# A change to a kernel

A Trainium2 kernel in raw Bass. Each change is traced through the code before it is run; then its result is given, and at the end why.

## The inputs

The reference program's inputs, by name, type and shape:

~~~text
x: float32 [32, 128, 128]
itok_B_0_2: int32 [32]
itok_B_0_7: int32 [32]
L0_cond_w1_nr: float32 [128, 128]
L0_cond_b1_nr: float32 [128]
L0_cond_w2_nr: float32 [128, 128]
L0_cond_b2_nr: float32 [128]
L0_cond_w1_tsr: float32 [128, 128]
L0_cond_b1_tsr: float32 [128]
L0_cond_w2_tsr: float32 [128, 128]
L0_cond_b2_tsr: float32 [128]
L0_cond_w1_sr: float32 [128, 256]
L0_cond_b1_sr: float32 [256]
L0_cond_w2_sr: float32 [256, 128]
L0_cond_b2_sr: float32 [128]
L0_cond_w3_sr: float32 [128, 128]
L0_cond_b3_sr: float32 [128]
L0_cond_gamma: float32 [128]
L0_cond_beta: float32 [128]
L1_cond_Wi: float32 [8, 128, 512]
L1_cond_bi: float32 [8, 512]
L1_cond_Wo: float32 [8, 512, 128]
L1_cond_bo: float32 [8, 128]
L1_cond_gamma: float32 [8, 128]
L1_cond_beta: float32 [8, 128]
~~~

## The kernel

This version passes the check below.

~~~python
from contextlib import ExitStack
import concourse.bass as bass
from concourse import mybir
P = 128
G = 4
ALU = mybir.AluOpType
ACT = mybir.ActivationFunctionType
F32 = mybir.dt.float32
I32 = mybir.dt.int32
EPS0 = 1e-5
EPS1 = 1e-12
def conditional_then_expert_layers(nc, x, indices, w0, rows0, cols0_dram, wi, wo, b_hid_dram, rows1, out):
    N, S, H = x.shape
    _, E, I = wi.shape
    NG = N // G
    KI = I // P
    BR = 4
    SR = 2
    LEAD = 3
    SLOTS = 8
    ALONE = N - G
    assert S == P and H == P and I == 4 * P and NG == 8
    assert w0.shape == (H, 9 * H) and rows0.shape == (5 * H,) and rows1.shape == (3 * E * H,)
    with ExitStack() as ctx:
        def sb(name, shape, dt=F32):
            return ctx.enter_context(nc.sbuf_tensor(name, shape, dt))
        def psum(name, shape):
            return ctx.enter_context(nc.psum_tensor(name, shape, F32))
        def sem(name):
            return ctx.enter_context(nc.semaphore(name))
        ident = sb("ident", [P, P])
        raw_idx = sb("raw_idx", [1, 2, N], I32)
        idx_tmp = sb("idx_tmp", [1, 2, N], I32)
        branch = sb("branch", [1, N], I32)
        expert_of = sb("expert_of", [1, N], I32)
        first_of = sb("first_of", [1, 3 * G], I32)
        tok = sb("tok", [P, N, H])
        n_tok = sb("n_tok", [P, 2, G, H])
        x1T = sb("x1T", [P, N, S])
        w_in = sb("w_in", [P, 4, H])
        w_first = sb("w_first", [P, 3, G, H])
        w_last = sb("w_last", [P, BR, H])
        w_mid = sb("w_mid", [P, 2, H])
        gb0_row = sb("gb0_row", [P, 2, H])
        cols0 = sb("cols0", [P, 7])
        SR_LO, SR_HI, MID, GAMMA, BETA = range(2, 7)
        b_fin = sb("b_fin", [P, BR])
        b_last = sb("b_last", [P, BR, H])
        w_hid = sb("w_hid", [P, SLOTS, I])
        wo_sb = sb("wo_sb", [P, E, KI, H])
        wo_early = sb("wo_early", [P, G, KI, H])
        b_hid = sb("b_hid", [P, E, KI])
        bo_row = sb("bo_row", [P, E, H])
        g1_row = sb("g1_row", [P, E, H])
        be1_row = sb("be1_row", [P, E, H])
        xT = sb("xT", [P, 2, G, S])
        h_lo = sb("h_lo", [P, 2, G, S])
        h_hi = sb("h_hi", [P, 2, G, S])
        h_fin = sb("h_fin", [P, 2, G, S])
        hidT = sb("hidT", [P, 2, KI, S])
        stats0 = sb("stats0", [P, G, 6])
        mv0 = sb("mv0", [P, 2, G, 2])
        var0 = sb("var0", [P, 2, G])
        rstd0 = sb("rstd0", [P, 2, G])
        stats1 = sb("stats1", [P, 2, 6])
        mv1 = sb("mv1", [P, 2, 2, 2])
        var1 = sb("var1", [P, 2, 2])
        rstd1 = sb("rstd1", [P, 2, 2])
        eps0 = sb("eps0", [P, G])
        eps1 = sb("eps1", [P, 2])
        gelu_fetched = sb("gelu_fetched", [P, 1])
        minus_half = sb("minus_half", [P, G])
        p_t = psum("p_t", [P, G, S])
        p_lo = psum("p_lo", [P, G, S])
        p_hi = psum("p_hi", [P, G, S])
        p_last = psum("p_last", [P, G, H])
        p_hid = [psum(f"p_hid{k}", [P, G, S]) for k in range(2)]
        p_out = [psum(f"p_out{k}", [P, G, H]) for k in range(2)]
        at_xT = [p_t, p_hid[0], p_t, p_out[1]] + [p_t] * (NG - 4)
        at_xT_0b = p_hid[1]
        at_lo = [p_lo, p_out[0]] + [p_lo] * (NG - 2)
        at_hi = [p_hi, p_out[1]] + [p_hi] * (NG - 2)
        at_last_0b = p_hid[1]
        at_end = [bank[:, 0, :] for bank in (p_out[0], p_lo, p_hi, p_last)]
        idx_loaded = sem("idx_loaded")
        x0_loaded = [sem(f"x0_loaded{k}") for k in range(2)]
        x_loaded = [None] + [sem(f"x_loaded{k}") for k in range(1, NG)]
        w_in_loaded = sem("w_in_loaded")
        w_hi_loaded = sem("w_hi_loaded")
        w_mid_loaded = sem("w_mid_loaded")
        w_last_loaded = sem("w_last_loaded")
        w_first_loaded = [sem(f"w_first_loaded{k}") for k in range(3)]
        w_hid_loaded = [sem(f"w_hid_loaded{k}") for k in range(SLOTS)]
        cols0_loaded = sem("cols0_loaded")
        b_last_loaded = sem("b_last_loaded")
        gb0_loaded = sem("gb0_loaded")
        b_hid_loaded = sem("b_hid_loaded")
        wo_loaded = sem("wo_loaded")
        wo_early_loaded = [sem(f"wo_early_loaded{k}") for k in range(G)]
        bo_loaded = sem("bo_loaded")
        rows_loaded = sem("rows_loaded")
        zeroed = sem("zeroed")
        ident_made = sem("ident_made")
        idx_step = sem("idx_step")
        idx_ready = sem("idx_ready")
        b_fin_ready = sem("b_fin_ready")
        w_first_copied = sem("w_first_copied")
        xT_done = sem("xT_done")
        xT_copied = sem("xT_copied")
        xT_copied_by_dve = sem("xT_copied_by_dve")
        first_done = sem("first_done")
        hi_done = sem("hi_done")
        lo_ready = sem("lo_ready")
        hi_ready = sem("hi_ready")
        mid_passed = sem("mid_passed")
        fin_ready = sem("fin_ready")
        last_done = sem("last_done")
        xb_ready = sem("xb_ready")
        y_ready = sem("y_ready")
        stats0_ready = sem("stats0_ready")
        mv0_ready = sem("mv0_ready")
        var0_ready = sem("var0_ready")
        rstd0_ready = sem("rstd0_ready")
        n_ready = sem("n_ready")
        residual_ready = sem("residual_ready")
        x1T_done = sem("x1T_done")
        x1T_copied = sem("x1T_copied")
        bo_ready = sem("bo_ready")
        biased = sem("biased")
        hid_done = sem("hid_done")
        hidT_ready = sem("hidT_ready")
        o_done = sem("o_done")
        r_ready = sem("r_ready")
        stats1_ready = sem("stats1_ready")
        mv1_ready = sem("mv1_ready")
        var1_ready = sem("var1_ready")
        var1_alone_ready = sem("var1_alone_ready")
        rstd1_ready = sem("rstd1_ready")
        centred = sem("centred")
        y1_ready = sem("y1_ready")
        scaled_by_act = sem("scaled_by_act")
        y1_by_pool = sem("y1_by_pool")
        stored = sem("stored")
        registers = {}
        def load_values(eng, name, src, first, count, top):
            for k in range(count):
                if f"{name}{k}" not in registers:
                    registers[f"{name}{k}"] = eng.alloc_register(f"{name}{k}")
            regs = [registers[f"{name}{k}"] for k in range(count)]
            eng.load(regs, src[0:1, first:first + count])
            return regs, [eng.snap(r, min_val=0, max_val=top) for r in regs]
        block = ctx.enter_context(nc.Block())
        def row(ap, first, n):
            return ap[first:first + n].rearrange("(a n) -> a n", a=1).broadcast_to([P, n])
        def flat(t):
            return t.rearrange("p a h -> p (a h)")
        def group(t, n):
            return t[:, n * G:(n + 1) * G, :]
        ZEROED = 6
        @block.sync
        def _(sp):
            def token_major(first, count):
                return x[first:first + count].rearrange("n s h -> s n h")
            def load_x(n):
                sp.dma_start(group(tok, n), token_major(n * G, G)).then_inc(x_loaded[n], 16)
            def load_w_first(n):
                _, br = load_values(sp, "sp_br", branch, n * G, G, BR - 1)
                if n >= 3:
                    sp.wait_ge(first_done, n - 2)
                for j in range(G):
                    sp.dma_start(w_first[:, n % 3, j, :], w0[:, bass.ds(br[j] * H, H)]).then_inc(w_first_loaded[n % 3], 16)
            def load_w_hid(first, count):
                _, ex = load_values(sp, "sp_ex", expert_of, first, count, E - 1)
                for j in range(count):
                    i = first + j
                    if i >= SLOTS:
                        sp.wait_ge(hid_done, i - SLOTS + 1)
                    sp.dma_start(w_hid[:, i % SLOTS, :], flat(wi[:, bass.ds(ex[j], 1), :])).then_inc(w_hid_loaded[i % SLOTS], 16)
                return ex
            def load_wo_early(first, ex):
                for j, e in enumerate(ex):
                    sp.dma_start(wo_early[:, first + j:first + j + 1], wo[:, bass.ds(e, 1)]).then_inc(wo_early_loaded[first + j], 16)
            def store(first, count, ready=None):
                sp.wait_ge(y1_ready, ready or first + count)
                sp.dma_start(out[first:first + count].rearrange("n s h -> s n h"), tok[:, first:first + count, :]).then_inc(stored, 16)
            for k in range(2):
                sp.dma_start(tok[:, 2 * k:2 * k + 2, :], token_major(2 * k, 2)).then_inc(x0_loaded[k], 16)
            load_x(1)
            sp.dma_start(flat(b_last[:, 0:3, :]), row(rows0, 0, 3 * H)).then_inc(b_last_loaded, 16)
            sp.dma_start(flat(w_mid[:]), w0[:, 7 * H:9 * H]).then_inc(w_mid_loaded, 16)
            load_x(2)
            sp.dma_start(flat(w_last[:, 0:3, :]), w0[:, 4 * H:7 * H]).then_inc(w_last_loaded, 16)
            sp.wait_ge(idx_ready, 1)
            ex = load_w_hid(0, 2)
            sp.dma_start(b_hid[:], b_hid_dram).then_inc(b_hid_loaded, 16)
            load_x(3)
            sp.dma_start(flat(gb0_row[:]), row(rows0, 3 * H, 2 * H)).then_inc(gb0_loaded, 16)
            sp.dma_start(flat(bo_row[:]), row(rows1, 0, E * H)).then_inc(bo_loaded, 16)
            load_wo_early(0, ex)
            ex = load_w_hid(2, 2)
            load_wo_early(2, ex)
            load_w_first(3)
            for k, t in enumerate((g1_row, be1_row)):
                sp.dma_start(flat(t[:]), row(rows1, (k + 1) * E * H, E * H)).then_inc(rows_loaded, 16)
            load_x(4)
            load_w_hid(4, 2)
            sp.dma_start(wo_sb[:], wo).then_inc(wo_loaded, 16)
            load_w_hid(6, 2)
            load_w_first(4)
            load_x(5)
            load_w_first(5)
            load_x(6)
            load_x(7)
            for g in range(NG):
                if g + 6 < NG:
                    load_w_first(g + 6)
                if g + 2 < NG:
                    load_w_hid((g + 2) * G, G)
                if 1 <= g < NG - 1:
                    store((g - 1) * G, G)
            store((NG - 2) * G, G)
            sp.wait_ge(y1_by_pool, 1)
            store(N - 4, 2, N - 3)
            store(N - 2, 1, N - 2)
            store(N - 1, 1, N - 1)
            sp.wait_ge(stored, 16 * (NG - 1 + 3))
        @block.gpsimd
        def _(pool):
            nc.gpsimd.memset(ident[:], 0.0).then_inc(zeroed, 1)
            pool.wait_ge(zeroed, 1)
            nc.gpsimd.affine_select(out=ident[:], in_=ident[:], compare_op=ALU.not_equal, fill=1.0, base=0,
                                    pattern=[[-1, P]], channel_multiplier=1).then_inc(ident_made, 1)
            nc.gpsimd.memset(eps0[:], EPS0).then_inc(zeroed, 1)
            nc.gpsimd.memset(b_last[:, 3, :], 0.0).then_inc(zeroed, 1)
            nc.gpsimd.memset(w_last[:, 3, :], 0.0).then_inc(zeroed, 1)
            nc.gpsimd.memset(minus_half[:], -0.5).then_inc(zeroed, 1)
            nc.gpsimd.memset(eps1[:], EPS1).then_inc(zeroed, 1)
            pool.wait_ge(zeroed, ZEROED)
            def add_last_bias(n):
                _, br = load_values(pool, "pool_br", branch, n * G, G, BR - 1)
                pool.wait_ge(xT_done, 2 * n + 2)
                for j in range(G):
                    at = tok[:, n * G + j:n * G + j + 1, :]
                    nc.gpsimd.tensor_tensor(out=at, in0=at, in1=b_last[:, bass.ds(br[j], 1), :], op=ALU.add).then_inc(xb_ready, 1)
            def invert_deviation0(n):
                par = n % 2
                pool.wait_ge(mv0_ready, n * G + G)
                nc.gpsimd.tensor_tensor(out=var0[:, par, :], in0=mv0[:, par, :, 1], in1=eps0[:], op=ALU.add).then_inc(var0_ready, 2)
                pool.wait_ge(var0_ready, 2 * n + 2)
                nc.gpsimd.tensor_tensor(out=rstd0[:, par, :], in0=var0[:, par, :], in1=minus_half[:], op=ALU.pow).then_inc(rstd0_ready, 2)
            def invert_deviation0_of_pair(p):
                js = slice(2 * p, 2 * p + 2)
                pool.wait_ge(mv0_ready, 2 * p + 2)
                nc.gpsimd.tensor_tensor(out=var0[:, 0, js], in0=mv0[:, 0, js, 1], in1=eps0[:, js], op=ALU.add).then_inc(var0_ready, 1)
                pool.wait_ge(var0_ready, p + 1)
                nc.gpsimd.tensor_tensor(out=rstd0[:, 0, js], in0=var0[:, 0, js], in1=minus_half[:, js], op=ALU.pow).then_inc(rstd0_ready, 1)
            def residual(n):
                pool.wait_ge(n_ready, n * G + G)
                nc.gpsimd.tensor_tensor(out=group(tok, n), in0=n_tok[:, n % 2],
                                        in1=gb0_row[:, 0:1, :].broadcast_to([P, G, H]), op=ALU.mult).then_inc(residual_ready, 1)
            def add_bo(n):
                _, ex = load_values(pool, "pool_ex", expert_of, n * G, G, E - 1)
                pool.wait_ge(residual_ready, n + 1)
                for j in range(G):
                    at = tok[:, n * G + j:n * G + j + 1, :]
                    nc.gpsimd.tensor_tensor(out=at, in0=at, in1=bo_row[:, bass.ds(ex[j], 1), :], op=ALU.add).then_inc(biased, 1)
            def invert_deviation1(u):
                par = u % 2
                if u > 1:
                    pool.wait_ge(y1_ready, 2 * u - 2)
                pool.wait_ge(mv1_ready, 2 * u + 2)
                nc.gpsimd.tensor_tensor(out=var1[:, par, :], in0=mv1[:, par, :, 1], in1=eps1[:], op=ALU.add).then_inc(var1_ready, 2)
                pool.wait_ge(var1_ready, 2 * u + 2)
                nc.gpsimd.tensor_tensor(out=rstd1[:, par, :], in0=var1[:, par, :], in1=minus_half[:, 0:2], op=ALU.pow).then_inc(rstd1_ready, 2)
            def invert_deviation1_alone(i):
                j = i % 2
                par = i // 2 % 2
                if j == 0:
                    pool.wait_ge(y1_ready, i - 2)
                pool.wait_ge(var1_alone_ready, i - ALONE + 1)
                nc.gpsimd.tensor_tensor(out=rstd1[:, par, j:j + 1], in0=var1[:, par, j:j + 1], in1=minus_half[:, 0:1], op=ALU.pow).then_inc(rstd1_ready, 1)
            pool.wait_ge(idx_ready, 1)
            pool.wait_ge(b_last_loaded, 16)
            add_last_bias(0)
            add_last_bias(1)
            add_last_bias(2)
            invert_deviation0_of_pair(0)
            invert_deviation0_of_pair(1)
            pool.wait_ge(gb0_loaded, 16)
            residual(0)
            invert_deviation0(1)
            pool.wait_ge(bo_ready, 1)
            add_bo(0)
            add_last_bias(3)
            residual(1)
            invert_deviation1(0)
            invert_deviation0(2)
            add_bo(1)
            residual(2)
            for g in range(NG - 1):
                n = g + LEAD
                if n + 1 < NG:
                    add_last_bias(n + 1)
                if n < NG:
                    invert_deviation0(n)
                invert_deviation1(2 * g + 1)
                if n - 1 < NG:
                    add_bo(n - 1)
                if n < NG:
                    residual(n)
                if g < NG - 2:
                    invert_deviation1(2 * g + 2)
            invert_deviation1_alone(ALONE)
            invert_deviation1_alone(ALONE + 1)
            _, ex = load_values(pool, "pool_ex", expert_of, ALONE, G, E - 1)
            at = tok[:, ALONE + 1:ALONE + 2, :]
            pool.wait_ge(scaled_by_act, 1)
            nc.gpsimd.tensor_tensor(out=at, in0=at, in1=be1_row[:, bass.ds(ex[1], 1), :], op=ALU.add).then_inc(y1_by_pool, 1)
            invert_deviation1_alone(N - 2)
            invert_deviation1_alone(N - 1)
        @block.tensor
        def _(pe):
            def transpose_x0(p):
                pe.wait_ge(x0_loaded[p], 16)
                for j in (2 * p, 2 * p + 1):
                    mm = nc.tensor.transpose((at_xT_0b if p else at_xT[0])[:, j, :], tok[:, j, :], ident[:])
                mm.then_inc(xT_done, 1)
            def transpose_x(n, seqs=range(G), after_mid=False):
                if seqs[0] == 0:
                    pe.wait_ge(x_loaded[n], 16)
                for j in seqs:
                    mm = nc.tensor.transpose(at_xT[n][:, j, :], tok[:, n * G + j, :], ident[:])
                    if after_mid and j == seqs[0]:
                        mm.then_inc(mid_passed, 1)
                if seqs[-1] == G - 1:
                    mm.then_inc(xT_done, 2)
            def first_product(n):
                if n in (2, 3):
                    pe.wait_ge(xT_copied_by_dve, n - 1)
                elif n > 0:
                    pe.wait_ge(xT_copied, 4 if n == 1 else 2 * n - 2)
                if n >= 3:
                    pe.wait_ge(w_first_loaded[n % 3], 16 * G * (n // 3))
                for j in range(G):
                    if n == 0 and j % 2 == 0:
                        pe.wait_ge(xT_copied, j // 2 + 1)
                    if n < 3:
                        pe.wait_ge(w_first_copied, n * G + j + 1)
                    mm = nc.tensor.matmul(at_lo[n][:, j, :], w_first[:, n % 3, j, :], xT[:, n % 2, j, :], start=True, stop=True)
                mm.then_inc(first_done, 1)
            def high_product(n):
                if n == 0:
                    pe.wait_ge(w_hi_loaded, 16)
                if n >= 2:
                    pe.wait_ge(hi_ready, n if n > 2 else 1)
                nc.tensor.matmul(flat(at_hi[n][:]), w_in[:, 3, :], flat(xT[:, n % 2]), start=True, stop=True).then_inc(hi_done, 1)
            def load_tile_experts(g):
                return load_values(pe, f"pe_ex{g % 2}_", expert_of, g * G, G, E - 1)[1]
            def load_branches(n):
                return load_values(pe, f"pe_br{n % 3}_", branch, n * G, G, BR - 1)
            def mid_product(n, c):
                pe.wait_ge(lo_ready, n + 1)
                pe.wait_ge(hi_ready, n + 1)
                for j in range(G):
                    with pe.If_eq(c[j], SR):
                        nc.tensor.matmul(at_lo[n][:, j, :], w_mid[:, 0, :], h_lo[:, n % 2, j, :], start=True, stop=False)
                        nc.tensor.matmul(at_lo[n][:, j, :], w_mid[:, 1, :], h_hi[:, n % 2, j, :], start=False, stop=True)
            def high_and_middle_around(n, j, c, between):
                at = at_lo[n][:, j, :]
                done = 4 + G * (n - 4) + j
                with pe.If_eq(c[j], SR):
                    pe.wait_ge(hi_ready, done)
                    nc.tensor.matmul(p_hi[:, j, :], w_in[:, 3, :], xT[:, n % 2, j, :], start=True, stop=True).then_inc(hi_done, 1)
                    between(False)
                    pe.wait_ge(lo_ready, n + 1)
                    pe.wait_ge(hi_ready, done + 1)
                    nc.tensor.matmul(at, w_mid[:, 0, :], h_lo[:, n % 2, j, :], start=True, stop=False)
                    nc.tensor.matmul(at, w_mid[:, 1, :], h_hi[:, n % 2, j, :], start=False, stop=True)
                with pe.Else():
                    between(True)
            def last_product(n, br):
                if n == 1:
                    pe.wait_ge(y_ready, 1)
                elif n >= 2:
                    pe.wait_ge(y_ready, 2 * n)
                for j in range(G):
                    pe.wait_ge(fin_ready, n * G + j + 1)
                    mm = nc.tensor.matmul((at_last_0b if n == 0 and j >= 2 else p_last)[:, j, :], h_fin[:, n % 2, j, :],
                                          flat(w_last[:, bass.ds(br[j], 1), :]), start=True, stop=True)
                    if n == 0 and j % 2 == 1:
                        mm.then_inc(last_done, 1)
                if n > 0:
                    mm.then_inc(last_done, 2)
            def transpose_n0(p):
                pe.wait_ge(n_ready, 2 * p + 2)
                for j in (2 * p, 2 * p + 1):
                    mm = nc.tensor.transpose(p_t[:, j, :], n_tok[:, 0, j, :], ident[:])
                mm.then_inc(x1T_done, 1)
            def transpose_n(n):
                pe.wait_ge(n_ready, n * G + G)
                for j in range(G):
                    mm = nc.tensor.transpose(p_t[:, j, :], n_tok[:, n % 2, j, :], ident[:])
                mm.then_inc(x1T_done, 2)
            def hidden(i, after_mid=False, for_hi=False):
                pe.wait_ge(w_hid_loaded[i % SLOTS], 16 * (i // SLOTS) + 16)
                pe.wait_ge(x1T_copied, 1 if i < 2 else 2 * (i // G) + 2)
                if i == 1:
                    pe.wait_ge(y_ready, 2)
                if i >= 2:
                    pe.wait_ge(hidT_ready, KI * (i - 1))
                for k in range(KI):
                    mm = nc.tensor.matmul(p_hid[i % 2][:, k, :], w_hid[:, i % SLOTS, k * P:(k + 1) * P], x1T[:, i, :],
                                          start=True, stop=True)
                    if k == 0 and after_mid:
                        mm.then_inc(mid_passed, 1)
                    if k == 0 and for_hi:
                        mm.then_inc(hi_done, 1)
                mm.then_inc(hid_done, 1)
            def output(i, e, after_mid=False, for_hi=False):
                out_at = at_end[i - ALONE] if i >= ALONE else p_out[i // 2 % 2][:, i % 2, :]
                if i < G:
                    pe.wait_ge(wo_early_loaded[i], 16)
                elif i == G:
                    pe.wait_ge(wo_loaded, 16)
                if i % 2 == 0 and i >= 4:
                    pe.wait_ge(r_ready, i // 2 - 1)
                if i == N - 1:
                    pe.wait_ge(biased, N)
                    nc.tensor.matmul(out_at, ident[:], tok[:, i, :], start=True, stop=False)
                for k in range(KI):
                    if k % 2 == 0:
                        pe.wait_ge(hidT_ready, KI * i + k + 2)
                    second = wo_early[:, i, k, :] if i < G else flat(wo_sb[:, bass.ds(e, 1), k, :])
                    mm = nc.tensor.matmul(out_at, hidT[:, i % 2, k, :], second, start=(k == 0 and i < N - 1), stop=(k == KI - 1))
                    if k == 0 and after_mid:
                        mm.then_inc(mid_passed, 1)
                    if k == 0 and for_hi:
                        mm.then_inc(hi_done, 1)
                mm.then_inc(o_done, 1)
            def keep_warm(count):
                for _ in range(count):
                    nc.tensor.transpose(p_last[:, 0, :], ident[:], ident[:])
            pe.wait_ge(ident_made, 1)
            keep_warm(12)
            transpose_x0(0)
            pe.wait_ge(idx_ready, 1)
            c0, br0 = load_branches(0)
            transpose_x0(1)
            c1, br1 = load_branches(1)
            transpose_x(1)
            pe.wait_ge(w_in_loaded, 16)
            first_product(0)
            high_product(0)
            first_product(1)
            transpose_x(2, range(0, 2))
            pe.wait_ge(w_mid_loaded, 16)
            mid_product(0, c0)
            transpose_x(2, range(2, 4), after_mid=True)
            high_product(1)
            pe.wait_ge(w_last_loaded, 16)
            pe.wait_ge(zeroed, ZEROED)
            last_product(0, br0)
            first_product(2)
            c2, br2 = load_branches(2)
            high_product(2)
            mid_product(1, c1)
            transpose_x(3, after_mid=True)
            transpose_n0(0)
            last_product(1, br1)
            hidden(0)
            transpose_n0(1)
            hidden(1)
            mid_product(2, c2)
            output(0, None, after_mid=True)
            c3, br3 = load_branches(3)
            hidden(2)
            output(1, None)
            last_product(2, br2)
            hidden(3)
            transpose_n(1)
            first_product(3)
            high_product(3)
            output(2, None)
            pe.wait_ge(x1T_copied, 4)
            transpose_x(4)
            mid_product(3, c3)
            hidden(4, after_mid=True)
            output(3, None)
            next_ex = load_tile_experts(1)
            next_branches = load_branches(4)
            last_product(3, br3)
            pe.wait_ge(xT_copied, 6)
            transpose_n(2)
            for g in range(1, NG):
                n = g + LEAD
                i = g * G
                ex, (c, br) = next_ex, next_branches
                if n < NG:
                    first_product(n)
                    hidden(i + 1)
                    high_and_middle_around(n, 0, c, lambda alone: output(i, ex[0], for_hi=alone))
                    high_and_middle_around(n, 1, c, lambda alone: hidden(i + 2, for_hi=alone))
                    if n + 1 < NG:
                        pe.wait_ge(x1T_copied, 2 * n - 2)
                        transpose_x(n + 1)
                    high_and_middle_around(n, 2, c, lambda alone: output(i + 1, ex[1], for_hi=alone))
                    if n + 1 < NG:
                        pe.wait_ge(xT_copied, 2 * n)
                    else:
                        pe.wait_ge(x1T_copied, 2 * n - 2)
                    transpose_n(n - 1)
                    high_and_middle_around(n, 3, c, lambda alone: hidden(i + 3, for_hi=alone))
                    output(i + 2, ex[2], after_mid=True)
                    hidden(i + G)
                    next_ex = load_tile_experts(g + 1)
                    if n + 1 < NG:
                        next_branches = load_branches(n + 1)
                    last_product(n, br)
                else:
                    hidden(i + 1)
                    output(i, ex[0])
                    hidden(i + 2)
                    output(i + 1, ex[1])
                    if n == NG + 1:
                        pe.wait_ge(x1T_copied, 2 * NG - 2)
                        transpose_n(NG - 1)
                    hidden(i + 3)
                    output(i + 2, ex[2])
                    if i + G < N:
                        hidden(i + G)
                        next_ex = load_tile_experts(g + 1)
                output(i + 3, ex[3])
        @block.scalar
        def _(act):
            act.dma_start(flat(raw_idx[:]), indices.rearrange("(a b) n -> a (b n)", a=1)).then_inc(idx_loaded, 16)
            act.dma_start(flat(w_in[:, 0:3, :]), w0[:, 0:3 * H]).then_inc(w_in_loaded, 16)
            act.dma_start(w_in[:, 3, :], w0[:, 3 * H:4 * H]).then_inc(w_hi_loaded, 16)
            act.dma_start(cols0[:], cols0_dram).then_inc(cols0_loaded, 16)
            act.wait_ge(zeroed, 2)
            nc.scalar.activation(gelu_fetched[:], eps0[:, 0:1], ACT.Gelu)
            def copy_xT0(p):
                act.wait_ge(xT_done, p + 1)
                js = slice(2 * p, 2 * p + 2)
                nc.scalar.copy(xT[:, 0, js], (at_xT_0b if p else at_xT[0])[:, js]).then_inc(xT_copied, 1)
            def copy_xT(n):
                act.wait_ge(xT_done, 2 * n + 2)
                nc.scalar.copy(xT[:, n % 2], at_xT[n][:]).then_inc(xT_copied, 2)
            def gelu_lo(n):
                act.wait_ge(first_done, n + 1)
                nc.scalar.activation(h_lo[:, n % 2], at_lo[n][:], ACT.Gelu, bias=cols0[:, SR_LO:SR_LO + 1]).then_inc(lo_ready, 1)
            def gelu_hi(n):
                act.wait_ge(hi_done, n + 1)
                nc.scalar.activation(h_hi[:, n % 2], at_hi[n][:], ACT.Gelu, bias=cols0[:, SR_HI:SR_HI + 1]).then_inc(hi_ready, 1)
            def gelu_hi_of(n, j):
                act.wait_ge(hi_done, 4 + G * (n - 4) + j + 1)
                nc.scalar.activation(h_hi[:, n % 2, j, :], p_hi[:, j, :], ACT.Gelu, bias=cols0[:, SR_HI:SR_HI + 1]).then_inc(hi_ready, 1)
            def gelu_fin(n):
                _, br = load_values(act, "act_br", branch, n * G, G, BR - 1)
                act.wait_ge(mid_passed, n + 1)
                if n >= 2:
                    act.wait_ge(last_done, 2 * n - 2)
                for j in range(G):
                    nc.scalar.activation(h_fin[:, n % 2, j, :], at_lo[n][:, j, :], ACT.Gelu,
                                         bias=b_fin[:, bass.ds(br[j], 1)]).then_inc(fin_ready, 1)
            def copy_x1T0(p):
                act.wait_ge(x1T_done, p + 1)
                js = slice(2 * p, 2 * p + 2)
                nc.scalar.activation(x1T[:, js, :], p_t[:, js, :], ACT.Identity, bias=cols0[:, BETA:BETA + 1],
                                     scale=cols0[:, GAMMA:GAMMA + 1]).then_inc(x1T_copied, 1)
            def copy_x1T(n):
                act.wait_ge(x1T_done, 2 * n + 2)
                nc.scalar.activation(group(x1T, n), p_t[:], ACT.Identity, bias=cols0[:, BETA:BETA + 1],
                                     scale=cols0[:, GAMMA:GAMMA + 1]).then_inc(x1T_copied, 2)
            def gelu_hidden(i, e):
                act.wait_ge(hid_done, i + 1)
                for k in range(KI):
                    nc.scalar.activation(hidT[:, i % 2, k, :], p_hid[i % 2][:, k, :], ACT.Gelu,
                                         bias=b_hid[:, bass.ds(e, 1), k]).then_inc(hidT_ready, 1)
            copy_xT0(0)
            copy_xT0(1)
            copy_xT(1)
            act.wait_ge(cols0_loaded, 16)
            gelu_lo(0)
            gelu_hi(0)
            act.wait_ge(idx_ready, 1)
            act.wait_ge(b_fin_ready, 2)
            gelu_fin(0)
            gelu_lo(1)
            gelu_hi(1)
            gelu_lo(2)
            gelu_hi(2)
            gelu_fin(1)
            copy_x1T0(0)
            act.wait_ge(b_hid_loaded, 16)
            _, ex = load_values(act, "act_ex", expert_of, 0, G, E - 1)
            gelu_hidden(0, ex[0])
            copy_x1T0(1)
            gelu_hidden(1, ex[1])
            gelu_fin(2)
            gelu_hidden(2, ex[2])
            copy_x1T(1)
            gelu_lo(3)
            gelu_hi(3)
            gelu_hidden(3, ex[3])
            copy_xT(4)
            _, ex = load_values(act, "act_ex", expert_of, G, G, E - 1)
            gelu_fin(3)
            gelu_hidden(4, ex[0])
            copy_x1T(2)
            for g in range(1, NG):
                n = g + LEAD
                i = g * G
                if n < NG:
                    gelu_lo(n)
                    gelu_hi_of(n, 0)
                    gelu_hidden(i + 1, ex[1])
                    gelu_hi_of(n, 1)
                    if n + 1 < NG:
                        copy_xT(n + 1)
                    gelu_hi_of(n, 2)
                    gelu_hidden(i + 2, ex[2])
                    gelu_hi_of(n, 3)
                    copy_x1T(n - 1)
                    gelu_fin(n)
                    gelu_hidden(i + 3, ex[3])
                else:
                    gelu_hidden(i + 1, ex[1])
                    gelu_hidden(i + 2, ex[2])
                    if n == NG + 1:
                        copy_x1T(NG - 1)
                    gelu_hidden(i + 3, ex[3])
                if i + G < N:
                    _, ex = load_values(act, "act_ex", expert_of, i + G, G, E - 1)
                    gelu_hidden(i + G, ex[0])
            act.wait_ge(rstd1_ready, ALONE + 2)
            act.wait_ge(centred, ALONE + 2)
            nc.scalar.activation(tok[:, ALONE + 1, :], tok[:, ALONE + 1, :], ACT.Identity, scale=rstd1[:, 0, 1:2]).then_inc(scaled_by_act, 1)
        @block.vector
        def _(dve):
            dve.wait_ge(idx_loaded, 16)
            nc.vector.tensor_scalar(idx_tmp[:, 0, :], raw_idx[:, 0, :], 0, 8, ALU.is_lt, ALU.mult).then_inc(idx_step, 1)
            nc.vector.tensor_scalar(idx_tmp[:, 1, :], raw_idx[:, 1, :], 0, E, ALU.is_lt, ALU.mult).then_inc(idx_step, 1)
            dve.wait_ge(idx_step, 2)
            nc.vector.tensor_tensor(branch[:], raw_idx[:, 0, :], idx_tmp[:, 0, :], ALU.max).then_inc(idx_step, 1)
            nc.vector.tensor_tensor(expert_of[:], raw_idx[:, 1, :], idx_tmp[:, 1, :], ALU.add).then_inc(idx_step, 1)
            dve.wait_ge(idx_step, 4)
            nc.vector.tensor_scalar(branch[:], branch[:], 3, None, ALU.min).then_inc(idx_step, 1)
            nc.vector.tensor_scalar(expert_of[:], expert_of[:], 0, E - 1, ALU.max, ALU.min).then_inc(idx_step, 1)
            dve.wait_ge(idx_step, 6)
            nc.vector.nop().then_inc(idx_ready, 1)
            nc.vector.tensor_scalar(first_of[:], branch[:, 0:3 * G], SR, None, ALU.min).then_inc(idx_step, 1)
            dve.wait_ge(idx_step, 7)
            def copy_w_first(n):
                _, br = load_values(dve, "dve_br", first_of, n * G, G, SR)
                for j in range(G):
                    nc.vector.tensor_copy(w_first[:, n, j:j + 1, :], w_in[:, bass.ds(br[j], 1), :]).then_inc(w_first_copied, 1)
            def copy_xT(n):
                dve.wait_ge(xT_done, 2 * n + 2)
                dve.wait_ge(hi_done, n - 1)
                nc.vector.tensor_copy(xT[:, n % 2], at_xT[n][:]).then_inc(xT_copied_by_dve, 1)
            def add_branch0(p):
                js = slice(2 * p, 2 * p + 2)
                dve.wait_ge(last_done, p + 1)
                dve.wait_ge(xb_ready, 2 * p + 2)
                nc.vector.tensor_tensor(tok[:, js, :], (at_last_0b if p else p_last)[:, js, :], tok[:, js, :], ALU.add).then_inc(y_ready, 1)
            def measure0(p):
                dve.wait_ge(y_ready, p + 1)
                for j in (2 * p, 2 * p + 1):
                    nc.vector.bn_stats(stats0[:, j, :], tok[:, j, :]).then_inc(stats0_ready, 1)
                dve.wait_ge(stats0_ready, 2 * p + 2)
                for j in (2 * p, 2 * p + 1):
                    nc.vector.bn_aggr(mv0[:, 0, j, :], stats0[:, j, :]).then_inc(mv0_ready, 1)
            def norm0_of_pair(p):
                dve.wait_ge(rstd0_ready, p + 1)
                for j in (2 * p, 2 * p + 1):
                    nc.vector.tensor_scalar(n_tok[:, 0, j, :], tok[:, j, :], mv0[:, 0, j, 0:1], rstd0[:, 0, j:j + 1],
                                            ALU.subtract, ALU.mult).then_inc(n_ready, 1)
            def add_branch(n):
                dve.wait_ge(last_done, 2 * n + 2)
                dve.wait_ge(xb_ready, n * G + G)
                nc.vector.tensor_tensor(group(tok, n), p_last[:], group(tok, n), ALU.add).then_inc(y_ready, 2)
            def take_stats0(n):
                dve.wait_ge(y_ready, 2 * n + 2)
                for j in range(G):
                    nc.vector.bn_stats(stats0[:, j, :], tok[:, n * G + j, :]).then_inc(stats0_ready, 1)
            def gather_stats0(n):
                dve.wait_ge(stats0_ready, n * G + G)
                for j in range(G):
                    nc.vector.bn_aggr(mv0[:, n % 2, j, :], stats0[:, j, :]).then_inc(mv0_ready, 1)
            def norm0(n):
                par = n % 2
                if n >= 2:
                    dve.wait_ge(x1T_done, 2 * n - 2)
                    dve.wait_ge(residual_ready, n - 1)
                dve.wait_ge(rstd0_ready, 2 * n + 2)
                for j in range(G):
                    nc.vector.tensor_scalar(n_tok[:, par, j, :], tok[:, n * G + j, :], mv0[:, par, j, 0:1], rstd0[:, par, j:j + 1],
                                            ALU.subtract, ALU.mult).then_inc(n_ready, 1)
            def add_expert(u):
                pair = tok[:, 2 * u:2 * u + 2, :]
                dve.wait_ge(o_done, 2 * u + 2)
                dve.wait_ge(biased, 2 * u + 2)
                nc.vector.tensor_tensor(pair, p_out[u % 2][:, 0:2, :], pair, ALU.add).then_inc(r_ready, 1)
            def take_stats1(u):
                dve.wait_ge(r_ready, u + 1)
                for j in range(2):
                    nc.vector.bn_stats(stats1[:, j, :], tok[:, 2 * u + j, :]).then_inc(stats1_ready, 1)
            def gather_stats1(u):
                dve.wait_ge(stats1_ready, 2 * u + 2)
                for j in range(2):
                    nc.vector.bn_aggr(mv1[:, u % 2, j, :], stats1[:, j, :]).then_inc(mv1_ready, 1)
            def centre(i, e, source=None):
                at = tok[:, i:i + 1, :]
                nc.vector.scalar_tensor_tensor(out=at, in0=at if source is None else source, scalar=mv1[:, i // 2 % 2, i % 2, 0:1], in1=g1_row[:, bass.ds(e, 1), :],
                                               op0=ALU.subtract, op1=ALU.mult).then_inc(centred, 1)
            def scale(i, e):
                at = tok[:, i:i + 1, :]
                dve.wait_ge(rstd1_ready, i + 1)
                dve.wait_ge(centred, i + 1)
                nc.vector.scalar_tensor_tensor(out=at, in0=at, scalar=rstd1[:, i // 2 % 2, i % 2:i % 2 + 1],
                                               in1=be1_row[:, bass.ds(e, 1), :], op0=ALU.mult, op1=ALU.add).then_inc(y1_ready, 1)
            def load_experts(g):
                return load_values(dve, f"dve_ex{g % 3}_", expert_of, g * G, G, E - 1)[1]
            def finish_pair(u, ex):
                dve.wait_ge(mv1_ready, 2 * u + 2)
                for j in range(2):
                    centre(2 * u + j, ex[2 * u % G + j])
                for j in range(2):
                    scale(2 * u + j, ex[2 * u % G + j])
            dve.wait_ge(w_in_loaded, 16)
            copy_w_first(0)
            copy_w_first(1)
            dve.wait_ge(cols0_loaded, 16)
            nc.vector.tensor_copy(b_fin[:, 0:2], cols0[:, 0:2]).then_inc(b_fin_ready, 1)
            nc.vector.tensor_copy(b_fin[:, 2:4], cols0[:, MID:MID + 2]).then_inc(b_fin_ready, 1)
            copy_w_first(2)
            copy_xT(2)
            add_branch0(0)
            measure0(0)
            add_branch0(1)
            measure0(1)
            norm0_of_pair(0)
            norm0_of_pair(1)
            add_branch(1)
            take_stats0(1)
            gather_stats0(1)
            copy_xT(3)
            dve.wait_ge(gb0_loaded, 16)
            dve.wait_ge(bo_loaded, 16)
            nc.vector.tensor_tensor(bo_row[:], bo_row[:], gb0_row[:, 1:2, :].broadcast_to([P, E, H]), ALU.add).then_inc(bo_ready, 1)
            norm0(1)
            add_expert(0)
            take_stats1(0)
            gather_stats1(0)
            add_branch(2)
            take_stats0(2)
            gather_stats0(2)
            ex = load_experts(0)
            dve.wait_ge(rows_loaded, 32)
            norm0(2)
            for g in range(NG - 2):
                n = g + LEAD
                ex_next = load_experts(g + 1)
                if n < NG:
                    add_branch(n)
                    take_stats0(n)
                add_expert(2 * g + 1)
                if n < NG:
                    gather_stats0(n)
                take_stats1(2 * g + 1)
                gather_stats1(2 * g + 1)
                finish_pair(2 * g, ex)
                if n < NG:
                    norm0(n)
                if g == NG - 3:
                    ex_end = load_experts(NG - 1)
                add_expert(2 * g + 2)
                take_stats1(2 * g + 2)
                gather_stats1(2 * g + 2)
                finish_pair(2 * g + 1, ex)
                ex = ex_next
            def add_expert_alone(i):
                dve.wait_ge(o_done, i + 1)
                dve.wait_ge(biased, i + 1)
                nc.vector.tensor_tensor(tok[:, i, :], at_end[i - ALONE], tok[:, i, :], ALU.add).then_inc(r_ready, 1)
                dve.wait_ge(r_ready, ALONE // 2 + i - ALONE + 1)
            def measure1_alone(i, at):
                par, j = i // 2 % 2, i % 2
                nc.vector.bn_stats(stats1[:, j, :], at).then_inc(stats1_ready, 1)
                dve.wait_ge(stats1_ready, i + 1)
                nc.vector.bn_aggr(mv1[:, par, j, :], stats1[:, j, :]).then_inc(mv1_ready, 1)
                dve.wait_ge(mv1_ready, i + 1)
                nc.vector.tensor_scalar(var1[:, par, j:j + 1], mv1[:, par, j, 1:2], EPS1, None, ALU.add).then_inc(var1_alone_ready, 1)
            finish_pair(ALONE // 2 - 2, ex)
            add_expert(ALONE // 2 - 1)
            take_stats1(ALONE // 2 - 1)
            gather_stats1(ALONE // 2 - 1)
            dve.wait_ge(mv1_ready, ALONE)
            for j in range(2):
                centre(ALONE - 2 + j, ex[2 + j])
            add_expert_alone(ALONE)
            measure1_alone(ALONE, tok[:, ALONE, :])
            for j in range(2):
                scale(ALONE - 2 + j, ex[2 + j])
            add_expert_alone(ALONE + 1)
            measure1_alone(ALONE + 1, tok[:, ALONE + 1, :])
            centre(ALONE, ex_end[0])
            scale(ALONE, ex_end[0])
            centre(ALONE + 1, ex_end[1])
            add_expert_alone(N - 2)
            measure1_alone(N - 2, tok[:, N - 2, :])
            centre(N - 2, ex_end[2])
            dve.wait_ge(o_done, N)
            measure1_alone(N - 1, at_end[3])
            centre(N - 1, ex_end[3], p_last[:, 0:1, :])
            scale(N - 2, ex_end[2])
            scale(N - 1, ex_end[3])
def kernel(**inputs):
    import numpy as _np
    import concourse.bacc as _bacc
    from concourse import mybir as _mybir
    from concourse.bass_utils import run_bass_kernel_spmd as _run
    a0 = {k[len("L0_cond_"):]: _np.asarray(v) for k, v in inputs.items() if k.startswith("L0_cond_")}
    a1 = {k[len("L1_cond_"):]: _np.asarray(v) for k, v in inputs.items() if k.startswith("L1_cond_")}
    h = a0["w1_nr"].shape[0]
    laid_out = {
        "x": _np.asarray(inputs["x"]),
        "indices": _np.stack([_np.asarray(inputs["itok_B_0_2"]), _np.asarray(inputs["itok_B_0_7"])]),
        "w0": _np.concatenate([a0["w1_nr"], a0["w1_tsr"], a0["w1_sr"], a0["w2_nr"], a0["w2_tsr"], a0["w3_sr"],
                               a0["w2_sr"][:h], a0["w2_sr"][h:]], axis=1),
        "rows0": _np.concatenate([a0["b2_nr"], a0["b2_tsr"], a0["b3_sr"], a0["gamma"], a0["beta"]]),
        "cols0": _np.stack([a0["b1_nr"], a0["b1_tsr"], a0["b1_sr"][:h], a0["b1_sr"][h:], a0["b2_sr"],
                            a0["gamma"], a0["beta"]], axis=1),
        "wi": a1["Wi"].transpose(1, 0, 2),
        "wo": a1["Wo"].reshape(a1["Wo"].shape[0], -1, h, h).transpose(2, 0, 1, 3),
        "b_hid": a1["bi"].reshape(-1, a1["bi"].shape[1] // h, h).transpose(2, 0, 1),
        "rows1": _np.concatenate([a1["bo"].ravel(), a1["gamma"].ravel(), a1["beta"].ravel()]),
    }
    nc = _bacc.Bacc("TRN2", target_bir_lowering=False, num_devices=1)
    arrays, args = {}, []
    for name, a in laid_out.items():
        a = _np.ascontiguousarray(a)
        arrays[f"in_{name}_dram"] = a
        args.append(nc.dram_tensor(f"in_{name}_dram", a.shape, _mybir.dt.from_np(a.dtype), kind="ExternalInput").ap())
    args.append(nc.dram_tensor("out_0_dram", laid_out["x"].shape, _mybir.dt.float32, kind="ExternalOutput").ap())
    conditional_then_expert_layers(nc, *args)
    r = _run(nc, [arrays], core_ids=[0])
    return r.results[0]["out_0_dram"]
~~~

## The check

Each version is built for the chip and then run in the instruction-level simulator with its race detector on. The run must end, and the outputs must be finite and agree with the reference within bounds. A version can fail by a data race, a semaphore race, a deadlock, NaN or inf, wrong values, a read of memory that it has not written, or a refusal by the build. The simulator fills memory that was never written with NaN and refuses most reads of bytes that still belong to an earlier tile. The race detector takes semaphore waits and drains, with what follows from them, as order. Queue order serves between TensorE's matmuls and transposes, except in the row-tile case below; on another engine it does not order a compute instruction's write after an earlier compute instruction's read, whatever the distance. It also counts as data races, when nothing orders them, two engines on one PSUM bank and 32-partition quadrant, reads included; two matmuls from different row tiles of one tiling mode into one bank and quadrant; and two Pool instructions in which different Q7 cores both read or both write the same 16 partitions, the cores being counted from each operand's start partition. A wait on an engine's compute instruction covers its earlier compute instructions. Most reads of SBUF or PSUM bytes last written under another tensor's name are refused, padding included.

## Change 1, to the kernel above

~~~diff
--- before.py
+++ after.py
@@ -29,6 +29,7 @@
         def sem(name):
             return ctx.enter_context(nc.semaphore(name))
         ident = sb("ident", [P, P])
+        nought = sb("nought", [P, P])
         raw_idx = sb("raw_idx", [1, 2, N], I32)
         idx_tmp = sb("idx_tmp", [1, 2, N], I32)
         branch = sb("branch", [1, N], I32)
@@ -101,6 +102,7 @@
         rows_loaded = sem("rows_loaded")
         zeroed = sem("zeroed")
         ident_made = sem("ident_made")
+        nought_made = sem("nought_made")
         idx_step = sem("idx_step")
         idx_ready = sem("idx_ready")
         b_fin_ready = sem("b_fin_ready")
@@ -194,9 +196,9 @@
             ex = load_w_hid(0, 2)
             sp.dma_start(b_hid[:], b_hid_dram).then_inc(b_hid_loaded, 16)
             load_x(3)
+            load_wo_early(0, ex)
             sp.dma_start(flat(gb0_row[:]), row(rows0, 3 * H, 2 * H)).then_inc(gb0_loaded, 16)
             sp.dma_start(flat(bo_row[:]), row(rows1, 0, E * H)).then_inc(bo_loaded, 16)
-            load_wo_early(0, ex)
             ex = load_w_hid(2, 2)
             load_wo_early(2, ex)
             load_w_first(3)
@@ -204,9 +206,9 @@
                 sp.dma_start(flat(t[:]), row(rows1, (k + 1) * E * H, E * H)).then_inc(rows_loaded, 16)
             load_x(4)
             load_w_hid(4, 2)
+            load_w_first(4)
             sp.dma_start(wo_sb[:], wo).then_inc(wo_loaded, 16)
             load_w_hid(6, 2)
-            load_w_first(4)
             load_x(5)
             load_w_first(5)
             load_x(6)
@@ -283,9 +285,9 @@
             pool.wait_ge(b_last_loaded, 16)
             add_last_bias(0)
             add_last_bias(1)
-            add_last_bias(2)
             invert_deviation0_of_pair(0)
             invert_deviation0_of_pair(1)
+            add_last_bias(2)
             pool.wait_ge(gb0_loaded, 16)
             residual(0)
             invert_deviation0(1)
@@ -334,11 +336,11 @@
                         mm.then_inc(mid_passed, 1)
                 if seqs[-1] == G - 1:
                     mm.then_inc(xT_done, 2)
-            def first_product(n):
-                if n in (2, 3):
-                    pe.wait_ge(xT_copied_by_dve, n - 1)
+            def first_product(n, after_mid=False):
+                if n in (1, 2, 3):
+                    pe.wait_ge(xT_copied_by_dve, n)
                 elif n > 0:
-                    pe.wait_ge(xT_copied, 4 if n == 1 else 2 * n - 2)
+                    pe.wait_ge(xT_copied, 2 * n - 4)
                 if n >= 3:
                     pe.wait_ge(w_first_loaded[n % 3], 16 * G * (n // 3))
                 for j in range(G):
@@ -347,13 +349,19 @@
                     if n < 3:
                         pe.wait_ge(w_first_copied, n * G + j + 1)
                     mm = nc.tensor.matmul(at_lo[n][:, j, :], w_first[:, n % 3, j, :], xT[:, n % 2, j, :], start=True, stop=True)
+                    if after_mid and j == 0:
+                        mm.then_inc(mid_passed, 1)
                 mm.then_inc(first_done, 1)
-            def high_product(n):
+            def high_product(n, after_mid=False):
                 if n == 0:
                     pe.wait_ge(w_hi_loaded, 16)
                 if n >= 2:
                     pe.wait_ge(hi_ready, n if n > 2 else 1)
-                nc.tensor.matmul(flat(at_hi[n][:]), w_in[:, 3, :], flat(xT[:, n % 2]), start=True, stop=True).then_inc(hi_done, 1)
+                seqs = slice(0, G)
+                if after_mid:
+                    nc.tensor.matmul(at_hi[n][:, 0, :], w_in[:, 3, :], xT[:, n % 2, 0, :], start=True, stop=True).then_inc(mid_passed, 1)
+                    seqs = slice(1, G)
+                nc.tensor.matmul(flat(at_hi[n][:, seqs]), w_in[:, 3, :], flat(xT[:, n % 2, seqs]), start=True, stop=True).then_inc(hi_done, 1)
             def load_tile_experts(g):
                 return load_values(pe, f"pe_ex{g % 2}_", expert_of, g * G, G, E - 1)[1]
             def load_branches(n):
@@ -439,41 +447,43 @@
                 mm.then_inc(o_done, 1)
             def keep_warm(count):
                 for _ in range(count):
-                    nc.tensor.transpose(p_last[:, 0, :], ident[:], ident[:])
+                    nc.tensor.matmul(p_last[:, 0, :], nought[:], nought[:], start=True, stop=True)
+            pe.wait_ge(nought_made, 1)
+            keep_warm(6)
             pe.wait_ge(ident_made, 1)
-            keep_warm(12)
-            transpose_x0(0)
             pe.wait_ge(idx_ready, 1)
             c0, br0 = load_branches(0)
+            transpose_x0(0)
+            keep_warm(1)
             transpose_x0(1)
+            keep_warm(1)
             c1, br1 = load_branches(1)
-            transpose_x(1)
             pe.wait_ge(w_in_loaded, 16)
             first_product(0)
             high_product(0)
-            first_product(1)
-            transpose_x(2, range(0, 2))
+            transpose_x(1)
             pe.wait_ge(w_mid_loaded, 16)
             mid_product(0, c0)
-            transpose_x(2, range(2, 4), after_mid=True)
-            high_product(1)
+            first_product(1, after_mid=True)
+            transpose_x(2)
             pe.wait_ge(w_last_loaded, 16)
             pe.wait_ge(zeroed, ZEROED)
             last_product(0, br0)
+            high_product(1)
             first_product(2)
-            c2, br2 = load_branches(2)
-            high_product(2)
             mid_product(1, c1)
-            transpose_x(3, after_mid=True)
+            high_product(2, after_mid=True)
             transpose_n0(0)
             last_product(1, br1)
+            c2, br2 = load_branches(2)
             hidden(0)
             transpose_n0(1)
             hidden(1)
+            transpose_x(3)
+            output(0, None)
             mid_product(2, c2)
-            output(0, None, after_mid=True)
             c3, br3 = load_branches(3)
-            hidden(2)
+            hidden(2, after_mid=True)
             output(1, None)
             last_product(2, br2)
             hidden(3)
@@ -489,7 +499,7 @@
             next_ex = load_tile_experts(1)
             next_branches = load_branches(4)
             last_product(3, br3)
-            pe.wait_ge(xT_copied, 6)
+            pe.wait_ge(xT_copied, 4)
             transpose_n(2)
             for g in range(1, NG):
                 n = g + LEAD
@@ -505,7 +515,7 @@
                         transpose_x(n + 1)
                     high_and_middle_around(n, 2, c, lambda alone: output(i + 1, ex[1], for_hi=alone))
                     if n + 1 < NG:
-                        pe.wait_ge(xT_copied, 2 * n)
+                        pe.wait_ge(xT_copied, 2 * n - 2)
                     else:
                         pe.wait_ge(x1T_copied, 2 * n - 2)
                     transpose_n(n - 1)
@@ -578,7 +588,6 @@
                                          bias=b_hid[:, bass.ds(e, 1), k]).then_inc(hidT_ready, 1)
             copy_xT0(0)
             copy_xT0(1)
-            copy_xT(1)
             act.wait_ge(cols0_loaded, 16)
             gelu_lo(0)
             gelu_hi(0)
@@ -587,14 +596,14 @@
             gelu_fin(0)
             gelu_lo(1)
             gelu_hi(1)
-            gelu_lo(2)
-            gelu_hi(2)
             gelu_fin(1)
             copy_x1T0(0)
+            gelu_lo(2)
             act.wait_ge(b_hid_loaded, 16)
             _, ex = load_values(act, "act_ex", expert_of, 0, G, E - 1)
             gelu_hidden(0, ex[0])
             copy_x1T0(1)
+            gelu_hi(2)
             gelu_hidden(1, ex[1])
             gelu_fin(2)
             gelu_hidden(2, ex[2])
@@ -637,6 +646,7 @@
             nc.scalar.activation(tok[:, ALONE + 1, :], tok[:, ALONE + 1, :], ACT.Identity, scale=rstd1[:, 0, 1:2]).then_inc(scaled_by_act, 1)
         @block.vector
         def _(dve):
+            nc.vector.memset(nought[:], 0.0).then_inc(nought_made, 1)
             dve.wait_ge(idx_loaded, 16)
             nc.vector.tensor_scalar(idx_tmp[:, 0, :], raw_idx[:, 0, :], 0, 8, ALU.is_lt, ALU.mult).then_inc(idx_step, 1)
             nc.vector.tensor_scalar(idx_tmp[:, 1, :], raw_idx[:, 1, :], 0, E, ALU.is_lt, ALU.mult).then_inc(idx_step, 1)
@@ -656,7 +666,8 @@
                     nc.vector.tensor_copy(w_first[:, n, j:j + 1, :], w_in[:, bass.ds(br[j], 1), :]).then_inc(w_first_copied, 1)
             def copy_xT(n):
                 dve.wait_ge(xT_done, 2 * n + 2)
-                dve.wait_ge(hi_done, n - 1)
+                if n > 1:
+                    dve.wait_ge(hi_done, n - 1)
                 nc.vector.tensor_copy(xT[:, n % 2], at_xT[n][:]).then_inc(xT_copied_by_dve, 1)
             def add_branch0(p):
                 js = slice(2 * p, 2 * p + 2)
@@ -734,6 +745,7 @@
             nc.vector.tensor_copy(b_fin[:, 0:2], cols0[:, 0:2]).then_inc(b_fin_ready, 1)
             nc.vector.tensor_copy(b_fin[:, 2:4], cols0[:, MID:MID + 2]).then_inc(b_fin_ready, 1)
             copy_w_first(2)
+            copy_xT(1)
             copy_xT(2)
             add_branch0(0)
             measure0(0)
~~~

### Trace

1. Hunks in order.
- `nought`, SBUF [128,128] fp32, 512 B per partition; semaphore `nought_made`.
- SP: `load_wo_early(0, ex)` goes before `gb0_row` and `bo_row`; `load_w_first(4)` goes before the `wo_sb` load.
- Pool: `add_last_bias(2)` goes after both pair inversions.
- `first_product`: waits on `xT_copied_by_dve` for n=1..3, on `xT_copied` 2n-4 later; optional `mid_passed` increment.
- `high_product`: optional split into columns 0 and 1..3.
- `keep_warm` multiplies `nought` into `p_last`; the PE prologue is reordered.
- `xT_copied` thresholds fall by 2 in two more places.
- ACT loses `copy_xT(1)`; `gelu_lo(2)` and `gelu_hi(2)` go later.
- DVE gains a memset, `copy_xT(1)`, and `if n > 1` before the `hi_done` wait.

2. Who writes `nought` before PE reads it? DVE begins with `memset(nought[:], 0.0).then_inc(nought_made, 1)`, before any wait; PE opens with `pe.wait_ge(nought_made, 1)`. Operands are SBUF fp32 128x128 and the output is 512 B inside the `p_last` bank, which is legal. `last_product(0)` later rewrites that bank with `start=True` on the same queue. `ident` is first read in `transpose_x0(0)`, after `ident_made`. Growth is 0.5 KiB.

3. Does the earlier `idx_ready` wait on PE make a cycle? DVE reaches `idx_ready` with only `idx_loaded` and its own `idx_step`, so no PE work is needed.

4. `xT_done`: the PE order is x0(0) 1, x0(1) 2, x(1) 4, x(2) 6, x(3) 8, x(4) 10. Sequence order is kept, so `2 * n + 2` in the copies and in `add_last_bias` still names the right transpose. Pool's in-place writes to `tok` therefore follow the transposes that read it.

5. `xT_copied` now has 2 after the two halves, 4 after n=4, 6 after n=5: 2n-4 after n. `first_product(4)` waits 4, the last one, n=7, waits 10. Before `transpose_n(2)` the wait is 4, the n=4 copy. In the loop the wait `2 * n - 2` is the copy of n+1: for n=4, 6; for n=6, 10. All agree. `xT_copied_by_dve` gives 1, 2, 3 for n=1, 2, 3, matching `pe.wait_ge(xT_copied_by_dve, n)`.

6. Are the `xT` slots overwritten too soon? Slot 1 gets its first data from `copy_xT(1)`, so no `hi_done` wait is needed. `copy_xT(2)` into slot 0 waits `hi_done` 1, after `first_product(0)` and `high_product(0)`, which had waited for both ACT halves. `copy_xT(3)` into slot 1 waits `hi_done` 2, given by `high_product(1)`, after `first_product(1)`. The split product increments `hi_done` only on its second matmul, so the counts stay 1, 2, 3, 4.

7. `mid_passed`: `first_product(1, after_mid=True)` gives 1 after `mid_product(0)`; `high_product(2, after_mid=True)` gives 2 after `mid_product(1)`; `hidden(2, after_mid=True)` gives 3 after `mid_product(2)`; `hidden(4)` gives 4. `gelu_fin(n)` wants n+1. The Trainium skill's TensorE page has matmuls start and finish in program order, so each increment covers the conditional matmuls before it.

8. Does the split in `high_product(2)` damage data in `p_hi`? Both matmuls use `start=True` in one bank. The PSUM page says this clears status bits over the bank, not data, and neither half accumulates. Columns 0..127 survive while 128..511 are written. The slices `[:, 1:4]` flatten to 384 contiguous columns on both sides. Before it, `hi_ready` 1 frees `p_hi` from `gelu_hi(0)`.

9. Bank reuse in the prologue.
- `p_t`: `transpose_x(2)` follows `first_product(0)`, which waited `xT_copied` 2. `transpose_n0(0)` follows `first_product(2)`, which waited for the DVE copy of x(2). `transpose_n0(1)` shares the bank with ACT's `copy_x1T0(0)`; between them `hidden(0)` waits `x1T_copied` 1.
- `p_hid[0]`: x(1) is read by DVE; `first_product(1)` waited for that copy before `hidden(0)` writes.
- `p_hid[1]`: the x0 half is read before `first_product(0)` finishes its waits; `hidden(1)` waits `y_ready` 2 for `add_branch0(1)`.
- `p_out[0]`: `first_product(1)`, then `gelu_lo(1)`; `mid_product(1)` waits `lo_ready` 2. `output(0)` follows `last_product(1)`, whose `fin_ready` 8 closes the `gelu_fin(1)` reads.
- `p_out[1]`: `high_product(1)` writes it first; `mid_product(1)` waits `hi_ready` 2 before `transpose_x(3)`. `output(2)` comes after `first_product(3)`, which waits for the DVE copy 3.
- `p_lo`: `first_product(2)` follows `last_product(0)`, whose `fin_ready` 4 covers `gelu_fin(0)`; `mid_product(2)` waits `lo_ready` 3.
- `p_last`: `last_product(1)` waits `y_ready` 1.

10. ACT's SBUF slots: `gelu_lo(2)` overwrites `h_lo` slot 0 after `first_done` 3, and `gelu_hi(2)` overwrites `h_hi` slot 0 after `hi_done` 3; both products follow `mid_product(0)` on PE. `gelu_hidden(2)` rewrites `hidT` slot 0 after `hid_done` 3, and `output(0)` precedes `hidden(2)`. Ordered by PE completion.

11. Deadlock, walked across engines. PE: `first_product(1)` needs DVE `copy_xT(1)`, whose `xT_done` 4 comes earlier on PE; DVE's preceding `copy_w_first(2)` needs only loads. `last_product(0)` needs `gelu_fin(0)`, released by `mid_passed` 1. `gelu_hi(1)` needs `high_product(1)`, which follows that. `first_product(2)` needs x(2)'s copy, `xT_done` 6 already issued. `mid_product(1)`, then `mid_passed` 2, `gelu_fin(1)`, and `copy_x1T0(0)` after `transpose_n0(0)`. The latter needs `n_ready` 2: DVE pairs use `last_done` 2 and `xb_ready` 4, Pool's inversions no longer stand behind `add_last_bias(2)`. `hidden(0)`, `transpose_n0(1)` and `hidden(1)` clear; `transpose_x(3)` needs only `x_loaded[3]`. `output(0)` needs `hidT_ready` 4 from `gelu_hidden(0)`, released by `hidden(0)`. `mid_product(2)` needs `gelu_hi(2)`, behind `copy_x1T0(1)`, already fed. `hidden(2)` then releases `gelu_fin(2)`. DVE's `copy_xT(3)` gets `xT_done` 8. No cycle.

12. SP: `load_w_first(4)` waits `first_done` 2, from `first_product(1)`, which depends on no later SP load. The `wo_sb` load is needed only at `output(4)`. `ex` for `load_wo_early(0, ex)` comes from `load_w_hid(0, 2)`, and no reload of `sp_ex0` intervenes.

13. Registers: `load_branches(2)` now follows `last_product(1)` and precedes `mid_product(2)`; `pe_br0_` is reloaded for n=3 after `last_product(0)`, so no live value is lost. Pool: `xb_ready` still rises in group order, and `var0_ready` still reaches 2 before `invert_deviation0(1)` wants 4. `stats0` reuse by group 1 follows `norm0_of_pair`, whose `rstd0_ready` wait descends from the `mv0_ready` of the aggregations.

14. No fault remains. The riskiest new access is DVE's `copy_xT(1)` out of `p_hid[0]` into `xT` slot 1, closed by `xT_done` 4 before it and `pe.wait_ge(xT_copied_by_dve, n)` after it. The forecast is a pass; the remaining doubt is a missed bank pair in the reordered prologue.

Verdict before the run: it passes the check (chance of passing: 90 in 100).

### Result

The version passed the check. It also gave the right result on a Trainium2 chip.

## Why change 1 passed

A near version failed with a data race:

~~~text
PsumBankConflict: PSUM bank conflict (core 0): PE WRITE(p_t) and the earlier Activation READ(p_t) both use PSUM bank 0, partitions 0-31, and nothing orders them: the earlier instruction is Activation instruction #20 and engine PE is only synchronized with Activation instructions through #19.
Prior Instruction I-3607 : ACT Activation wait:S[x1T_done]>=1 out=[dt.float32@x1T_set:[[4096, 128], [1, 256]]] in=[dt.float32@p_t_set:[[512, 128], [1, 256]], dt.float32@cols0_set+6:[[7, 128], [1, 1]], dt.float32@cols0_set+5:[[7, 128], [1, 1]], 0] func=ActivationFunctionType.Identity  update:S[x1T_copied]++1
[cut]
~~~

From that version to this one:

~~~diff
--- before.py
+++ after.py
@@ -477,6 +477,6 @@
             last_product(1, br1)
             c2, br2 = load_branches(2)
+            hidden(0)
             transpose_n0(1)
-            hidden(0)
             hidden(1)
             transpose_x(3)
@@ -600,8 +600,8 @@
             copy_x1T0(0)
             gelu_lo(2)
-            copy_x1T0(1)
             act.wait_ge(b_hid_loaded, 16)
             _, ex = load_values(act, "act_ex", expert_of, 0, G, E - 1)
             gelu_hidden(0, ex[0])
+            copy_x1T0(1)
             gelu_hi(2)
             gelu_hidden(1, ex[1])
~~~

PE's `transpose_n0(1)` writes the second half of `p_t` while ACT's `copy_x1T0(0)` reads the first half. Different columns do not help: the PSUM page and the message count any two engines on one bank and quadrant.

In this version `hidden(0)` stands between `transpose_n0(0)` and `transpose_n0(1)`. For i=0 it executes `pe.wait_ge(x1T_copied, 1 if i < 2 else 2 * (i // G) + 2)`, a wait for 1, which `copy_x1T0(0)` gives. `transpose_n0(1)` itself waits only `n_ready` 4, a DVE count that does not depend on that copy.

The near version issued `transpose_n0(1)` before `hidden(0)`. PE's last ACT wait was then `fin_ready` 8 in `last_product(1)`. By the printed ACT code, counting its four DMA starts, the eighth `gelu_fin` activation is ACT instruction #19 and `copy_x1T0(0)` is #20. The message says the same: synchronized through #19, and I-3607 is #20, waiting `x1T_done` >= 1 and incrementing `x1T_copied`. The PE write is not identified by id; it is likely the first transpose of `transpose_n0(1)`.

The ACT hunk, moving `copy_x1T0(1)`, adds no order between these two accesses.

The trace in hindsight. The forecast was right. Step 9 decided it: it named `transpose_n0(1)` against `copy_x1T0(0)` on `p_t` and closed the pair with "between them `hidden(0)` waits `x1T_copied` 1", exactly the line whose displacement broke the near version. Step 14 ranked `copy_xT(1)` as riskiest instead; that access is also closed, by the two waits quoted there.

Recounted: `xT_copied` 2, 4, 6, 8, 10 for the halves and n=4 to 7; `hi_done` 1 to 4; `mid_passed` 1 to 4; `xT_done` 1, 2, 4, 6, 8, 10. The result settles the remaining doubt about a missed bank pair for this run; the pass on the chip is a separate run.

To carry over. When a PE prologue is reordered, check for each PSUM bank written again that a wait issued earlier on PE covers the other engine's last read of that bank, even when that wait sits inside a neighbouring helper and the columns differ.
